# Start-up weight split moved partly to ScalarE with per-chunk hand-off, and LayerNorm statistics reordered in the VectorE slot

A Trainium2 kernel in raw Bass, reviewed for correctness before it was run.

## The reference

~~~python
import numpy as np
import jax
import jax.numpy as jnp
def _softmax(x, axis=-1):
    return jax.nn.softmax(x, axis=axis)
def _gelu(x):
    return jax.nn.gelu(x, approximate=True)
def _silu(x):
    return jax.nn.silu(x)
def _sigmoid(x):
    return jax.nn.sigmoid(x)
def _layernorm(x, axis=-1, eps=1e-05):
    m = jnp.mean(x, axis=axis, keepdims=True)
    v = jnp.var(x, axis=axis, keepdims=True)
    return (x - m) / jnp.sqrt(v + eps)
def _scatter_add(tgt, idx, src, axis=0):
    return tgt.at[idx].add(src)
def _segment_sum(src, seg, n):
    return jax.ops.segment_sum(src, seg, n)
kernel_name = 'mk_adj_resnorm_d1_adj_r2_bd756d'
def setup_inputs(seed: int=0):
    np.random.seed(seed)
    _w = jnp.asarray
    def _rec_inputs():
        import jax
        import jax.numpy as jnp
        _gk = jax.random.key(seed)
        x = -0.0001538 + 1 * jax.random.normal(jax.random.fold_in(_gk, 1), (64, 128, 384), jnp.float32)
        _a = jax.random.bernoulli(jax.random.fold_in(_gk, 2), 0.0625, (64, 128, 128))
        _a = jnp.logical_or(_a, jnp.swapaxes(_a, -1, -2))
        _a = jnp.logical_or(_a, jnp.eye(128, dtype=bool))
        _af = _a.astype(jnp.float32)
        _af = _af * jax.random.uniform(jax.random.fold_in(_gk, 3), (64, 128, 128), jnp.float32, 0.05, 0.999992)
        adj = _af
        return (x, adj)
    x, adj = _rec_inputs()
    def _L0_gnn_setup():
        import jax, jax.numpy as jnp
        import numpy as np
        B, N, D, H = (8, 512, 384, 12)
        HD = D // H
        def _split_heads(x):
            b, n, _ = x.shape
            return x.reshape(b, n, H, HD).transpose(0, 2, 1, 3)
        key = jax.random.key(seed)
        ks = jax.random.split(key, 10)
        input_graph = jax.random.normal(ks[0], (B, N, D), dtype=jnp.float32)
        u = jax.random.uniform(ks[1], (B, N, N), dtype=jnp.float32)
        keep = jax.random.uniform(ks[2], (B, N, N)) < 0.15
        adj = jnp.where(keep, u, 0.0)
        s = 1.0 / np.sqrt(D)
        Wq = jax.random.normal(ks[3], (D, D), dtype=jnp.float32) * s
        bq = jnp.zeros((D,), dtype=jnp.float32)
        Wk = jax.random.normal(ks[4], (D, D), dtype=jnp.float32) * s
        bk = jnp.zeros((D,), dtype=jnp.float32)
        Wv = jax.random.normal(ks[5], (D, D), dtype=jnp.float32) * s
        bv = jnp.zeros((D,), dtype=jnp.float32)
        beta = jnp.asarray(0.1, dtype=jnp.float32)
        return {'input_graph': input_graph, 'adj': adj, 'Wq': Wq, 'bq': bq, 'Wk': Wk, 'bk': bk, 'Wv': Wv, 'bv': bv, 'beta': beta}
    _L0_gnn_all = _L0_gnn_setup()
    _L0_gnn_in = {k: v for k, v in _L0_gnn_all.items() if k in ('Wq', 'bq', 'Wk', 'bk', 'Wv', 'bv', 'beta')}
    del _L0_gnn_all
    return {'x': x, 'adj': adj, 'L0_gnn_Wq': _L0_gnn_in['Wq'], 'L0_gnn_bq': _L0_gnn_in['bq'], 'L0_gnn_Wk': _L0_gnn_in['Wk'], 'L0_gnn_bk': _L0_gnn_in['bk'], 'L0_gnn_Wv': _L0_gnn_in['Wv'], 'L0_gnn_bv': _L0_gnn_in['bv'], 'L0_gnn_beta': _L0_gnn_in['beta']}
def reference(x, adj, L0_gnn_Wq, L0_gnn_bq, L0_gnn_Wk, L0_gnn_bk, L0_gnn_Wv, L0_gnn_bv, L0_gnn_beta):
    import jax
    import jax.numpy as jnp
    def _L0_gnn_ref(input_graph, adj, Wq, bq, Wk, bk, Wv, bv, beta):
        import jax, jax.numpy as jnp
        import numpy as np
        B, N, D, H = (8, 512, 384, 12)
        HD = D // H
        def _split_heads(x):
            b, n, _ = x.shape
            return x.reshape(b, n, H, HD).transpose(0, 2, 1, 3)
        q = _split_heads(input_graph @ Wq + bq)
        k = _split_heads(input_graph @ Wk + bk)
        v = _split_heads(input_graph @ Wv + bv)
        scores = jnp.einsum('bhqd,bhkd->bhqk', q, k) / jnp.sqrt(jnp.asarray(HD, input_graph.dtype))
        adj_e = adj[:, None, :, :]
        scores = scores + beta * adj_e
        scores = jnp.where(adj_e > 0, scores, jnp.asarray(-9000000000000000.0, scores.dtype))
        probs = jax.nn.softmax(scores, axis=-1)
        out = jnp.einsum('bhqk,bhkd->bhqd', probs, v)
        return out.transpose(0, 2, 1, 3).reshape(input_graph.shape[0], input_graph.shape[1], D)
    x = _layernorm(x + _L0_gnn_ref(x, adj, L0_gnn_Wq, L0_gnn_bq, L0_gnn_Wk, L0_gnn_bk, L0_gnn_Wv, L0_gnn_bv, L0_gnn_beta), axis=-1)
    return x
_drawn_inputs = setup_inputs
def setup_inputs(seed=0):
    import zlib
    import numpy as np
    out = dict(_drawn_inputs(seed))
    spreads = {'L0_gnn_bq': (0.0, 0.274), 'L0_gnn_bk': (0.0, 0.8), 'L0_gnn_bv': (0.0, 0.1)}
    factors = {}
    for name, (base, spread) in spreads.items():
        noise = np.random.default_rng([zlib.crc32(name.encode()), seed]).standard_normal(out[name].shape)
        drawn = base * np.exp(spread * noise) if base else spread * noise
        out[name] = jnp.asarray(drawn.astype(out[name].dtype))
    for name, factor in factors.items():
        out[name] = (out[name] * factor).astype(out[name].dtype)
    return out
~~~

## The kernel before

This version passed the check below.

~~~python
from contextlib import ExitStack
import concourse.bass as bass
from concourse import mybir
F32 = mybir.dt.float32
F32R = mybir.dt.float32r
ACT = mybir.ActivationFunctionType
ALU = mybir.AluOpType
AX_X = mybir.AxisListType.X
MASKED = -9000000000000000.0
EPS = 1e-5
def graph_attention(nc, xT, x, adj, wq, wk, wv, bq, bk, bv, beta, identity, out):
    B, N, D = x.shape
    P = 128
    H = 12
    HD = D // H
    C = D // P
    J = H // C
    PAIRS = B // 2
    W2 = 2 * N
    SCALE = float(HD) ** -0.5
    LOOPED = (1, PAIRS // 2 - 1)
    with ExitStack() as ctx:
        def sb(name, shape, dt=F32):
            return ctx.enter_context(nc.sbuf_tensor(name, shape, dt))
        def sem(name):
            return ctx.enter_context(nc.semaphore(name))
        w_raw = sb("w_raw", [P, 3, C, D])
        w_hi = sb("w_hi", [P, 3, C, D], F32R)
        w_lo = sb("w_lo", [P, 3, C, D], F32R)
        ident = sb("ident", [P, P])
        bq_col = sb("bq_col", [P, C])
        bqs_col = sb("bqs_col", [P, C])
        bk_col = sb("bk_col", [P, C])
        bv_row = sb("bv_row", [P, D])
        beta_col = sb("beta_col", [P, 1])
        power = sb("power", [P, 1])
        eps = sb("eps", [P, 1])
        warm = sb("warm", [P, 1])
        xT_raw = [sb(f"xT_raw{i}", [P, C, W2]) for i in range(2)]
        xT_hi = [sb(f"xT_hi{i}", [P, C, W2], F32R) for i in range(2)]
        xT_lo = [sb(f"xT_lo{i}", [P, C, W2], F32R) for i in range(2)]
        qT = [sb(f"qT{i}", [P, C, W2]) for i in range(2)]
        kT = [sb(f"kT{i}", [P, C, W2]) for i in range(2)]
        v = [sb(f"v{i}", [P, 2, D]) for i in range(2)]
        adj_raw = [sb(f"adj_raw{i}", [P, 2, N]) for i in range(2)]
        mask_neg = sb("mask_neg", [P, 2, N])
        mask_pos = sb("mask_pos", [P, 2, N])
        mask = [sb(f"mask{i}", [P, 2, N]) for i in range(2)]
        logits = [sb(f"logits{i}", [P, J, C, N]) for i in range(2)]
        neg_max = [sb(f"neg_max{i}", [P, H]) for i in range(2)]
        probs = [sb(f"probs{i}", [P, J, C, N]) for i in range(2)]
        row_sum = [sb(f"row_sum{i}", [P, J, C]) for i in range(4)]
        probsT = [sb(f"probsT{i}", [P, J, C, N]) for i in range(2)]
        attT = [sb(f"attT{i}", [P, C, N]) for i in range(2)]
        inv_sum = sb("inv_sum", [P, J, C])
        attended = sb("attended", [P, D])
        x_nat = [sb(f"x_nat{i}", [P, 2, D]) for i in range(2)]
        x_bv = [sb(f"x_bv{i}", [P, 2, D]) for i in range(2)]
        y = [sb(f"y{i}", [P, D]) for i in range(2)]
        stats = sb("stats", [P, 6])
        mean_var = [sb(f"mean_var{i}", [P, 2]) for i in range(2)]
        var_eps = sb("var_eps", [P, 1])
        rstd = [sb(f"rstd{i}", [P, 1]) for i in range(2)]
        normed = [sb(f"normed{i}", [P, 2, D]) for i in range(2)]
        ps_score = ctx.enter_context(nc.psum_tensor("ps_score", [P, J, 512], F32))
        ps_proj = ctx.enter_context(nc.psum_tensor("ps_proj", [P, 2, 512], F32))
        ps_attT = ctx.enter_context(nc.psum_tensor("ps_attT", [P, 512], F32))
        ps_att = ctx.enter_context(nc.psum_tensor("ps_att", [P, 512], F32))
        w_loaded = sem("w_loaded")
        const_loaded = sem("const_loaded")
        xT_loaded = [sem(f"xT_loaded{i}") for i in range(2)]
        x_loaded = [sem(f"x_loaded{i}") for i in range(2)]
        adj_loaded = [sem(f"adj_loaded{i}") for i in range(2)]
        out_stored = [sem(f"out_stored{i}") for i in range(2)]
        w_hi_ready = sem("w_hi_ready")
        w_ready = sem("w_ready")
        bqs_ready = sem("bqs_ready")
        power_ready = sem("power_ready")
        xhi_ready = sem("xhi_ready")
        xT_ready = sem("xT_ready")
        mneg_ready = sem("mneg_ready")
        mask_ready = sem("mask_ready")
        xbv_ready = sem("xbv_ready")
        proj_done = sem("proj_done")
        qk_copied = sem("qk_copied")
        v_copied = sem("v_copied")
        scores_done = sem("scores_done")
        logits_ready = sem("logits_ready")
        max_ready = sem("max_ready")
        probs_ready = sem("probs_ready")
        turned_a = sem("turned_a")
        turned_b = sem("turned_b")
        probsT_a = sem("probsT_a")
        probsT_b = sem("probsT_b")
        attT_done = sem("attT_done")
        attT_copied = sem("attT_copied")
        att_done = sem("att_done")
        inv_ready = sem("inv_ready")
        att_scaled = sem("att_scaled")
        y_ready = sem("y_ready")
        stats_ready = sem("stats_ready")
        meanvar_ready = sem("meanvar_ready")
        var_ready = sem("var_ready")
        rstd_ready = sem("rstd_ready")
        normed_ready = sem("normed_ready")
        def graph_exists(p, s, back):
            return not isinstance(p, int) or 0 <= 2 * p + s - back < B
        def pair_exists(p):
            return not isinstance(p, int) or p < PAIRS
        block = ctx.enter_context(nc.Block())
        @block.sync
        def _(sp):
            def load_xT(p, par):
                sp.dma_start(xT_raw[par][:], xT[bass.ds(p, 1)].rearrange("a p c n -> p (a c) n"))\
                    .then_inc(xT_loaded[par], 16)
            def load_x(p, par):
                sp.dma_start(x_nat[par][:], x[bass.ds(2 * p, 2)].rearrange("b n d -> n b d"))\
                    .then_inc(x_loaded[par], 16)
            def load_adj(p, par):
                sp.dma_start(adj_raw[par][:], adj[bass.ds(2 * p, 2)].rearrange("b n m -> n b m"))\
                    .then_inc(adj_loaded[par], 16)
            def pair(p, par):
                if pair_exists(p):
                    if not isinstance(p, int) or p >= 2:
                        sp.wait_ge(xbv_ready, p - 1)
                    load_x(p, par)
                if pair_exists(p + 2):
                    sp.wait_ge(mask_ready, p + 1)
                    load_adj(p + 2, par)
                if pair_exists(p + 3):
                    sp.wait_ge(xT_ready, p + 2)
                    load_xT(p + 3, 1 - par)
                if graph_exists(p, 0, 4):
                    sp.wait_ge(normed_ready, 2 * p - 2)
                    sp.dma_start(out[bass.ds(2 * p - 4, 2)].rearrange("b n d -> n b d"), normed[par][:])\
                        .then_inc(out_stored[par], 16)
            sp.dma_start(w_raw[:, 0], wq.rearrange("(c p) n -> p c n", p=P)).then_inc(w_loaded, 16)
            load_xT(0, 0)
            sp.dma_start(w_raw[:, 1], wk.rearrange("(c p) n -> p c n", p=P)).then_inc(w_loaded, 16)
            sp.dma_start(w_raw[:, 2], wv.rearrange("(c p) n -> p c n", p=P)).then_inc(w_loaded, 16)
            load_xT(1, 1)
            load_adj(0, 0)
            load_adj(1, 1)
            sp.wait_ge(xT_ready, 1)
            load_xT(2, 0)
            pair(0, 0)
            pair(1, 1)
            with sp.Fori(LOOPED[0], LOOPED[1] - 1) as quad:
                pair(2 * quad, 0)
                pair(2 * quad + 1, 1)
            for p in range(PAIRS - 4, PAIRS + 2):
                pair(p, p % 2)
            for par in range(2):
                sp.wait_ge(out_stored[par], 16 * PAIRS // 2)
        @block.tensor
        def _(pe):
            def scores(p, par, s):
                pe.wait_ge(qk_copied, 6 * p + 6)
                if graph_exists(p, s, 2):
                    pe.wait_ge(probsT_a, 2 * p + s - 1)
                    pe.wait_ge(probsT_b, 2 * p + s - 1)
                elif graph_exists(p, s, 1):
                    pe.wait_ge(logits_ready, 2 * p + s)
                for c in range(C):
                    for j in range(J):
                        rows = slice(HD * j, HD * j + HD)
                        mm = pe.matmul(ps_score[:, j, c * N:(c + 1) * N], qT[par][rows, c, s * N:(s + 1) * N],
                                       kT[par][rows, c, s * N:(s + 1) * N], start=True, stop=True)
                mm.then_inc(scores_done, 1)
            def turn_back(p, par, s):
                pe.wait_ge(attT_copied, 2 * p + s - 1)
                if graph_exists(p, s, 3):
                    pe.wait_ge(att_scaled, 2 * p + s - 2)
                for c in range(C):
                    mm = pe.transpose(ps_att[:, c * P:(c + 1) * P], attT[s][:, c, :], ident[:])
                mm.then_inc(att_done, 1)
            def turn_probs(p, s):
                pe.wait_ge(probs_ready, 2 * p + s)
                if graph_exists(p, s, 0):
                    pe.wait_ge(logits_ready, 2 * p + s + 1)
                for j in range(J):
                    for c in range(C):
                        mm = pe.transpose(ps_score[:, j, c * N:(c + 1) * N], probs[1 - s][:, j, c, :], ident[:])
                    if j == J // 2 - 1:
                        mm.then_inc(turned_a, 1)
                mm.then_inc(turned_b, 1)
            def attend(p, par, s):
                pe.wait_ge(probsT_a, 2 * p + s)
                pe.wait_ge(probsT_b, 2 * p + s)
                if graph_exists(p, s, 2):
                    pe.wait_ge(attT_copied, 2 * p + s - 1)
                if s:
                    pe.wait_ge(v_copied, 2 * p + 2)
                v_of = v[par] if s else v[1 - par]
                for c in range(C):
                    for j in range(J):
                        h = J * c + j
                        mm = pe.matmul(ps_attT[HD * j:HD * j + HD, c * N:(c + 1) * N],
                                       v_of[:, 1 - s, h * HD:(h + 1) * HD], probsT[1 - s][:, j, c, :],
                                       start=True, stop=True)
                mm.then_inc(attT_done, 1)
            def project(p, par, u):
                if u == 0:
                    pe.wait_ge(xT_ready, p + 1)
                if isinstance(p, int) and p == 0:
                    pe.wait_ge(w_ready, u // 3 + 1)
                if u >= 2:
                    pe.wait_ge(qk_copied, 6 * p + u - 1)
                elif not isinstance(p, int) or p > 0:
                    pe.wait_ge(v_copied, 2 * p - 1 + u)
                passes = ((w_hi, xT_hi), (w_lo, xT_hi), (w_hi, xT_lo))
                n = 0
                for c in range(C):
                    for w_half, x_half in passes:
                        if u < 6:
                            m = u % C
                            mm = pe.matmul(ps_proj[:, u % 2, 0:W2], w_half[:, u // C, c, m * P:(m + 1) * P],
                                           x_half[par][:, c, :], start=(n == 0), stop=(n == 3 * C - 1))
                        else:
                            mm = pe.matmul(ps_proj[:, u % 2, 0:D], x_half[par][:, c, (u - 6) * N:(u - 5) * N],
                                           w_half[:, 2, c, :], start=(n == 0), stop=(n == 3 * C - 1))
                        n += 1
                mm.then_inc(proj_done, 1)
            def slot(p, par, s):
                if graph_exists(p, s, 0):
                    scores(p, par, s)
                if graph_exists(p, s, 2):
                    turn_back(p, par, s)
                for half in range(2):
                    if pair_exists(p + 1):
                        project(p + 1, 1 - par, 4 * s + 2 * half)
                        project(p + 1, 1 - par, 4 * s + 2 * half + 1)
                    if graph_exists(p, s, 1):
                        if half == 0:
                            turn_probs(p, s)
                        else:
                            attend(p, par, s)
            for u in range(8):
                project(0, 0, u)
            pe.wait_ge(const_loaded, 16 * 5)
            for p in range(2):
                for s in range(2):
                    slot(p, p % 2, s)
            with pe.Fori(*LOOPED) as quad:
                for par in range(2):
                    for s in range(2):
                        slot(2 * quad + par, par, s)
            for p in range(PAIRS - 2, PAIRS + 1):
                for s in range(2):
                    slot(p, p % 2, s)
        @block.scalar
        def _(act):
            def exps(p, par, s, back, first, last):
                t = (s + back) % 2
                if first == 0:
                    act.wait_ge(max_ready, 2 * p + s - back + 1)
                    if graph_exists(p, s, back + 2):
                        act.wait_ge(turned_b, 2 * p + s - back - 1)
                for i in range(first, last):
                    j, c = i // C, i % C
                    e = act.activation(probs[t][:, j, c, :], logits[t][:, j, c, :], ACT.Exp,
                                       bias=neg_max[t][:, i:i + 1],
                                       accum_out=row_sum[(2 * par + s - back) % 4][:, j, c:c + 1])
                if last == H:
                    e.then_inc(probs_ready, 1)
            def copy_qk(p, par, u):
                act.wait_ge(proj_done, 8 * p + u + 1)
                if u == 0 and (not isinstance(p, int) or p >= 2):
                    act.wait_ge(scores_done, 2 * p - 2)
                dst, bias, scale = (qT, bqs_col, SCALE) if u < C else (kT, bk_col, 1.0)
                act.activation(dst[par][:, u % C, :], ps_proj[:, u % 2, 0:W2], ACT.Identity,
                               bias=bias[:, u % C:u % C + 1], scale=scale).then_inc(qk_copied, 1)
            def copy_probsT(p, s):
                act.wait_ge(turned_a, 2 * p + s)
                if graph_exists(p, s, 3):
                    act.wait_ge(attT_done, 2 * p + s - 2)
                act.copy(probsT[1 - s][:, 0:J // 2].rearrange("p j c n -> p j (c n)"),
                         ps_score[:, 0:J // 2, 0:D]).then_inc(probsT_a, 1)
            def slot(p, par, s):
                units = range(4 * s, min(4 * s + 4, 6)) if pair_exists(p + 1) else ()
                if graph_exists(p, s, 1):
                    exps(p, par, s, 1, 8, H)
                for u in units[0:2]:
                    copy_qk(p + 1, 1 - par, u)
                if graph_exists(p, s, 1):
                    copy_probsT(p, s)
                if graph_exists(p, s, 0):
                    exps(p, par, s, 0, 0, 4)
                for u in units[2:3]:
                    copy_qk(p + 1, 1 - par, u)
                if graph_exists(p, s, 0):
                    exps(p, par, s, 0, 4, 6)
                for u in units[3:4]:
                    copy_qk(p + 1, 1 - par, u)
                if graph_exists(p, s, 0):
                    exps(p, par, s, 0, 6, 8)
            act.wait_ge(const_loaded, 16 * 5)
            act.mul(bqs_col[:], bq_col[:], SCALE).then_inc(bqs_ready, 1)
            act.wait_ge(bqs_ready, 1)
            act.activation(warm[:], bqs_col[:, 0:1], ACT.Exp)
            for u in range(6):
                copy_qk(0, 0, u)
            for p in range(2):
                for s in range(2):
                    slot(p, p % 2, s)
            with act.Fori(*LOOPED) as quad:
                for par in range(2):
                    for s in range(2):
                        slot(2 * quad + par, par, s)
            for p in range(PAIRS - 2, PAIRS + 1):
                for s in range(2):
                    slot(p, p % 2, s)
        @block.vector
        def _(dve):
            def count(p, n):
                return n * p
            def split_w(i):
                dve.wait_ge(w_loaded, 16 * 3)
                dve.tensor_copy(w_hi[:, i], w_raw[:, i]).then_inc(w_hi_ready, 1)
                dve.wait_ge(w_hi_ready, i + 1)
                dve.tensor_tensor(w_lo[:, i], w_raw[:, i], w_hi[:, i], ALU.subtract).then_inc(w_ready, 1)
            def split_x(p, par, n):
                dve.wait_ge(xT_loaded[par], 16 * n)
                if not isinstance(p, int) or p >= 2:
                    dve.wait_ge(proj_done, 8 * p - 8)
                dve.tensor_copy(xT_hi[par][:], xT_raw[par][:]).then_inc(xhi_ready, 1)
                dve.wait_ge(xhi_ready, p + 1)
                dve.tensor_tensor(xT_lo[par][:], xT_raw[par][:], xT_hi[par][:], ALU.subtract)\
                    .then_inc(xT_ready, 1)
            def make_mask(p, par, n):
                dve.wait_ge(adj_loaded[par], 16 * n)
                dve.tensor_scalar(mask_neg[:], adj_raw[par][:], 0.0, MASKED, ALU.is_le, ALU.mult)
                dve.tensor_scalar(mask_pos[:], adj_raw[par][:], 0.0, beta_col[:], ALU.max, ALU.mult)\
                    .then_inc(mneg_ready, 1)
                dve.wait_ge(mneg_ready, p + 1)
                dve.tensor_tensor(mask[par][:], mask_neg[:], mask_pos[:], ALU.add).then_inc(mask_ready, 1)
            def make_logits(p, par, s):
                b = 2 * p + s
                dve.wait_ge(scores_done, b + 1)
                if s == 0:
                    dve.wait_ge(mask_ready, p + 1)
                if graph_exists(p, s, 2):
                    dve.wait_ge(probs_ready, b - 1)
                of_graph = mask[par][:, s, :].unsqueeze(1).unsqueeze(1).broadcast_to([P, J, C, N])
                if graph_exists(p, s, 3):
                    dve.wait_ge(stats_ready, b - 2)
                dve.tensor_tensor(logits[s][:], ps_score[:, :, 0:D].rearrange("p j (c n) -> p j c n", c=C),
                                  of_graph, ALU.add).then_inc(logits_ready, 1)
                if graph_exists(p, s, 3):
                    dve.bn_aggr(mean_var[1 - s][:], stats[:]).then_inc(meanvar_ready, 1)
                dve.wait_ge(logits_ready, b + 1)
                dve.tensor_reduce(neg_max[s][:], logits[s][:].rearrange("p j c n -> p (j c) n"), AX_X, ALU.max,
                                  negate=True).then_inc(max_ready, 1)
            def copy_probsT(p, s):
                dve.wait_ge(turned_b, 2 * p + s)
                if graph_exists(p, s, 3):
                    dve.wait_ge(attT_done, 2 * p + s - 2)
                dve.tensor_copy(probsT[1 - s][:, J // 2:J].rearrange("p j c n -> p j (c n)"),
                                ps_score[:, J // 2:J, 0:D]).then_inc(probsT_b, 1)
            def copy_v(p, par, g):
                dve.wait_ge(proj_done, 8 * p + 7 + g)
                if not isinstance(p, int) or p >= 2:
                    dve.wait_ge(attT_done, 2 * p - 2)
                dve.tensor_copy(v[par][:, g, :], ps_proj[:, g, 0:D]).then_inc(v_copied, 1)
            def copy_attT(p, s):
                dve.wait_ge(attT_done, 2 * p + s)
                if graph_exists(p, s, 3):
                    dve.wait_ge(att_done, 2 * p + s - 2)
                dve.tensor_copy(attT[1 - s][:].rearrange("p c n -> p (c n)"), ps_attT[:, 0:D])\
                    .then_inc(attT_copied, 1)
            def residual(p, par, s):
                n = 2 * p + s - 2
                t = 1 - s
                dve.wait_ge(probs_ready, n)
                dve.reciprocal(inv_sum[:], row_sum[(2 * par + s - 3) % 4][:]).then_inc(inv_ready, 1)
                dve.wait_ge(inv_ready, n)
                dve.wait_ge(att_done, n)
                dve.tensor_tensor(attended[:].rearrange("p (c j d) -> p c j d", c=C, j=J),
                                  ps_att[:, 0:D].rearrange("p (c j d) -> p c j d", c=C, j=J),
                                  inv_sum[:].rearrange("p j c -> p c j").unsqueeze(3).broadcast_to([P, C, J, HD]),
                                  ALU.mult).then_inc(att_scaled, 1)
                dve.wait_ge(att_scaled, n)
                dve.wait_ge(xbv_ready, p if s else p - 1)
                if graph_exists(p, s, 5):
                    dve.wait_ge(normed_ready, n - 2)
                x_of = x_bv[1 - par] if s else x_bv[par]
                dve.tensor_tensor(y[t][:], attended[:], x_of[:, 1 - s, :], ALU.add).then_inc(y_ready, 1)
                dve.wait_ge(y_ready, n)
                dve.bn_stats(stats[:], y[t][:]).then_inc(stats_ready, 1)
            def normalize(p, par, s, stored):
                n = 2 * p + s - 3
                dve.wait_ge(rstd_ready, n)
                if s == 0 and stored is not None:
                    dve.wait_ge(out_stored[par], 16 * stored)
                dve.tensor_scalar(normed[par][:, s, :], y[s][:], mean_var[s][:, 0:1], rstd[s][:, 0:1],
                                  ALU.subtract, ALU.mult).then_inc(normed_ready, 1)
            def slot(p, par, s, quad):
                if graph_exists(p, s, 4):
                    stored = quad - 1 if not isinstance(p, int) or p >= 4 else None
                    normalize(p, par, s, stored)
                if graph_exists(p, s, 3):
                    residual(p, par, s)
                if graph_exists(p, s, 0):
                    make_logits(p, par, s)
                elif graph_exists(p, s, 3):
                    dve.wait_ge(stats_ready, 2 * p + s - 2)
                    dve.bn_aggr(mean_var[1 - s][:], stats[:]).then_inc(meanvar_ready, 1)
                if graph_exists(p, s, 1):
                    copy_probsT(p, s)
                if s == 0:
                    if pair_exists(p + 2):
                        split_x(p + 2, par, quad + 2)
                else:
                    if pair_exists(p + 1):
                        copy_v(p + 1, 1 - par, 0)
                        make_mask(p + 1, 1 - par, quad + 1 + par)
                        copy_v(p + 1, 1 - par, 1)
                if graph_exists(p, s, 1):
                    copy_attT(p, s)
            split_w(0)
            split_x(0, 0, 1)
            split_w(1)
            split_w(2)
            split_x(1, 1, 1)
            dve.wait_ge(const_loaded, 16 * 5)
            make_mask(0, 0, 1)
            copy_v(0, 0, 0)
            copy_v(0, 0, 1)
            for p in range(2):
                for s in range(2):
                    slot(p, p % 2, s, p // 2)
            with dve.Fori(*LOOPED) as quad:
                for par in range(2):
                    for s in range(2):
                        slot(2 * quad + par, par, s, quad)
            for p in range(PAIRS - 2, PAIRS + 2):
                for s in range(2):
                    slot(p, p % 2, s, p // 2)
        @block.gpsimd
        def _(pool):
            def add_bv(p, par, n):
                pool.wait_ge(x_loaded[par], 16 * n)
                if not isinstance(p, int) or p >= 2:
                    pool.wait_ge(y_ready, 2 * p - 2)
                pool.tensor_tensor(x_bv[par][:], x_nat[par][:], bv_row[:].unsqueeze(1).broadcast_to([P, 2, D]),
                                   ALU.add).then_inc(xbv_ready, 1)
            def make_rstd(p, s):
                n = 2 * p + s - 2
                t = 1 - s
                pool.wait_ge(meanvar_ready, n)
                pool.tensor_tensor(var_eps[:], mean_var[t][:, 1:2], eps[:], ALU.add).then_inc(var_ready, 1)
                pool.wait_ge(var_ready, n)
                if graph_exists(p, s, 5):
                    pool.wait_ge(normed_ready, n - 2)
                pool.tensor_tensor(rstd[t][:], var_eps[:], power[:], ALU.pow).then_inc(rstd_ready, 1)
            def slot(p, par, s, quad):
                if s == 0 and pair_exists(p - 1) and (not isinstance(p, int) or p >= 1):
                    add_bv(p - 1, 1 - par, quad + par)
                if graph_exists(p, s, 3):
                    make_rstd(p, s)
            pool.memset(eps[:], EPS)
            pool.memset(power[:], -0.5).then_inc(power_ready, 1)
            pool.dma_start(ident[:], identity).then_inc(const_loaded, 16)
            pool.dma_start(bq_col[:], bq).then_inc(const_loaded, 16)
            pool.dma_start(bk_col[:], bk).then_inc(const_loaded, 16)
            pool.dma_start(bv_row[:], bv.to_broadcast([P, D])).then_inc(const_loaded, 16)
            pool.dma_start(beta_col[:], beta.to_broadcast([P, 1])).then_inc(const_loaded, 16)
            pool.wait_ge(power_ready, 1)
            pool.wait_ge(const_loaded, 16 * 5)
            for p in range(2):
                for s in range(2):
                    slot(p, p % 2, s, p // 2)
            with pool.Fori(*LOOPED) as quad:
                for par in range(2):
                    for s in range(2):
                        slot(2 * quad + par, par, s, quad)
            for p in range(PAIRS - 2, PAIRS + 2):
                for s in range(2):
                    slot(p, p % 2, s, p // 2)
def kernel(x, adj, L0_gnn_Wq, L0_gnn_bq, L0_gnn_Wk, L0_gnn_bk, L0_gnn_Wv, L0_gnn_bv, L0_gnn_beta):
    import numpy as np
    import concourse.bacc as bacc
    from concourse.bass_utils import run_bass_kernel_spmd
    B, N, D = x.shape
    C = D // 128
    x = np.ascontiguousarray(x)
    arrays = {
        "xT": np.ascontiguousarray(x.reshape(B // 2, 2, N, C, 128).transpose(0, 4, 3, 1, 2)
                                   .reshape(B // 2, 128, C, 2 * N)),
        "x": x,
        "adj": np.ascontiguousarray(adj),
        "wq": np.ascontiguousarray(L0_gnn_Wq),
        "wk": np.ascontiguousarray(L0_gnn_Wk),
        "wv": np.ascontiguousarray(L0_gnn_Wv),
        "bq": np.ascontiguousarray(np.asarray(L0_gnn_bq).reshape(C, 128).T),
        "bk": np.ascontiguousarray(np.asarray(L0_gnn_bk).reshape(C, 128).T),
        "bv": np.ascontiguousarray(np.asarray(L0_gnn_bv).reshape(1, D)),
        "beta": np.ascontiguousarray(np.asarray(L0_gnn_beta).reshape(1, 1)),
        "identity": np.eye(128, dtype=np.float32),
    }
    nc = bacc.Bacc("TRN2", target_bir_lowering=False, num_devices=1)
    args = [nc.dram_tensor(f"in_{n}", a.shape, mybir.dt.from_np(a.dtype), kind="ExternalInput").ap()
            for n, a in arrays.items()]
    out = nc.dram_tensor("out", (B, N, D), mybir.dt.float32, kind="ExternalOutput").ap()
    graph_attention(nc, *args, out)
    r = run_bass_kernel_spmd(nc, [{f"in_{n}": a for n, a in arrays.items()}], core_ids=[0])
    return r.results[0]["out"]
~~~

## The change

The change shortens the start-up and the VectorE critical path. Each weight matrix gets its own load semaphore, ScalarE rounds each 128-row chunk to float32r, VectorE computes the low half chunk by chunk, and the first projections start as chunks arrive. In each steady-state slot, the logits add is issued before `bn_stats`, so PE is released earlier. `bn_aggr` moves behind the `probsT` copy.

~~~diff
--- before.py
+++ after.py
@@ -65,9 +65,9 @@
         ps_score = ctx.enter_context(nc.psum_tensor("ps_score", [P, J, 512], F32))
         ps_proj = ctx.enter_context(nc.psum_tensor("ps_proj", [P, 2, 512], F32))
         ps_attT = ctx.enter_context(nc.psum_tensor("ps_attT", [P, 512], F32))
         ps_att = ctx.enter_context(nc.psum_tensor("ps_att", [P, 512], F32))
-        w_loaded = sem("w_loaded")
+        w_loaded = [sem(f"w_loaded_{n}") for n in "qkv"]
         const_loaded = sem("const_loaded")
         xT_loaded = [sem(f"xT_loaded{i}") for i in range(2)]
         x_loaded = [sem(f"x_loaded{i}") for i in range(2)]
         adj_loaded = [sem(f"adj_loaded{i}") for i in range(2)]
@@ -133,12 +133,11 @@
                 if graph_exists(p, 0, 4):
                     sp.wait_ge(normed_ready, 2 * p - 2)
                     sp.dma_start(out[bass.ds(2 * p - 4, 2)].rearrange("b n d -> n b d"), normed[par][:])\
                         .then_inc(out_stored[par], 16)
-            sp.dma_start(w_raw[:, 0], wq.rearrange("(c p) n -> p c n", p=P)).then_inc(w_loaded, 16)
             load_xT(0, 0)
-            sp.dma_start(w_raw[:, 1], wk.rearrange("(c p) n -> p c n", p=P)).then_inc(w_loaded, 16)
-            sp.dma_start(w_raw[:, 2], wv.rearrange("(c p) n -> p c n", p=P)).then_inc(w_loaded, 16)
+            for i, w in enumerate((wq, wk, wv)):
+                sp.dma_start(w_raw[:, i], w.rearrange("(c p) n -> p c n", p=P)).then_inc(w_loaded[i], 16)
             load_xT(1, 1)
             load_adj(0, 0)
             load_adj(1, 1)
             sp.wait_ge(xT_ready, 1)
@@ -201,17 +200,17 @@
                 mm.then_inc(attT_done, 1)
             def project(p, par, u):
                 if u == 0:
                     pe.wait_ge(xT_ready, p + 1)
-                if isinstance(p, int) and p == 0:
-                    pe.wait_ge(w_ready, u // 3 + 1)
                 if u >= 2:
                     pe.wait_ge(qk_copied, 6 * p + u - 1)
                 elif not isinstance(p, int) or p > 0:
                     pe.wait_ge(v_copied, 2 * p - 1 + u)
                 passes = ((w_hi, xT_hi), (w_lo, xT_hi), (w_hi, xT_lo))
                 n = 0
                 for c in range(C):
+                    if isinstance(p, int) and p == 0:
+                        pe.wait_ge(w_ready, C * (u // 3) + c + 1)
                     for w_half, x_half in passes:
                         if u < 6:
                             m = u % C
                             mm = pe.matmul(ps_proj[:, u % 2, 0:W2], w_half[:, u // C, c, m * P:(m + 1) * P],
@@ -293,8 +292,12 @@
                 for u in units[3:4]:
                     copy_qk(p + 1, 1 - par, u)
                 if graph_exists(p, s, 0):
                     exps(p, par, s, 0, 6, 8)
+            for i in range(3):
+                act.wait_ge(w_loaded[i], 16)
+                for c in range(C):
+                    act.copy(w_hi[:, i, c], w_raw[:, i, c]).then_inc(w_hi_ready, 1)
             act.wait_ge(const_loaded, 16 * 5)
             act.mul(bqs_col[:], bq_col[:], SCALE).then_inc(bqs_ready, 1)
             act.wait_ge(bqs_ready, 1)
             act.activation(warm[:], bqs_col[:, 0:1], ACT.Exp)
@@ -314,12 +317,12 @@
         def _(dve):
             def count(p, n):
                 return n * p
             def split_w(i):
-                dve.wait_ge(w_loaded, 16 * 3)
-                dve.tensor_copy(w_hi[:, i], w_raw[:, i]).then_inc(w_hi_ready, 1)
-                dve.wait_ge(w_hi_ready, i + 1)
-                dve.tensor_tensor(w_lo[:, i], w_raw[:, i], w_hi[:, i], ALU.subtract).then_inc(w_ready, 1)
+                for c in range(C):
+                    dve.wait_ge(w_hi_ready, C * i + c + 1)
+                    dve.tensor_tensor(w_lo[:, i, c], w_raw[:, i, c], w_hi[:, i, c], ALU.subtract)\
+                        .then_inc(w_ready, 1)
             def split_x(p, par, n):
                 dve.wait_ge(xT_loaded[par], 16 * n)
                 if not isinstance(p, int) or p >= 2:
                     dve.wait_ge(proj_done, 8 * p - 8)
@@ -341,15 +344,12 @@
                     dve.wait_ge(mask_ready, p + 1)
                 if graph_exists(p, s, 2):
                     dve.wait_ge(probs_ready, b - 1)
                 of_graph = mask[par][:, s, :].unsqueeze(1).unsqueeze(1).broadcast_to([P, J, C, N])
-                if graph_exists(p, s, 3):
-                    dve.wait_ge(stats_ready, b - 2)
                 dve.tensor_tensor(logits[s][:], ps_score[:, :, 0:D].rearrange("p j (c n) -> p j c n", c=C),
                                   of_graph, ALU.add).then_inc(logits_ready, 1)
-                if graph_exists(p, s, 3):
-                    dve.bn_aggr(mean_var[1 - s][:], stats[:]).then_inc(meanvar_ready, 1)
-                dve.wait_ge(logits_ready, b + 1)
+            def make_max(p, s):
+                dve.wait_ge(logits_ready, 2 * p + s + 1)
                 dve.tensor_reduce(neg_max[s][:], logits[s][:].rearrange("p j c n -> p (j c) n"), AX_X, ALU.max,
                                   negate=True).then_inc(max_ready, 1)
             def copy_probsT(p, s):
                 dve.wait_ge(turned_b, 2 * p + s)
@@ -384,10 +384,11 @@
                 if graph_exists(p, s, 5):
                     dve.wait_ge(normed_ready, n - 2)
                 x_of = x_bv[1 - par] if s else x_bv[par]
                 dve.tensor_tensor(y[t][:], attended[:], x_of[:, 1 - s, :], ALU.add).then_inc(y_ready, 1)
-                dve.wait_ge(y_ready, n)
-                dve.bn_stats(stats[:], y[t][:]).then_inc(stats_ready, 1)
+            def statistics(p, s):
+                dve.wait_ge(y_ready, 2 * p + s - 2)
+                dve.bn_stats(stats[:], y[1 - s][:]).then_inc(stats_ready, 1)
             def normalize(p, par, s, stored):
                 n = 2 * p + s - 3
                 dve.wait_ge(rstd_ready, n)
                 if s == 0 and stored is not None:
@@ -401,13 +402,18 @@
                 if graph_exists(p, s, 3):
                     residual(p, par, s)
                 if graph_exists(p, s, 0):
                     make_logits(p, par, s)
-                elif graph_exists(p, s, 3):
+                if graph_exists(p, s, 3):
+                    statistics(p, s)
+                if graph_exists(p, s, 0):
+                    make_max(p, s)
+                if graph_exists(p, s, 3):
                     dve.wait_ge(stats_ready, 2 * p + s - 2)
-                    dve.bn_aggr(mean_var[1 - s][:], stats[:]).then_inc(meanvar_ready, 1)
                 if graph_exists(p, s, 1):
                     copy_probsT(p, s)
+                if graph_exists(p, s, 3):
+                    dve.bn_aggr(mean_var[1 - s][:], stats[:]).then_inc(meanvar_ready, 1)
                 if s == 0:
                     if pair_exists(p + 2):
                         split_x(p + 2, par, quad + 2)
                 else:
@@ -416,10 +422,10 @@
                         make_mask(p + 1, 1 - par, quad + 1 + par)
                         copy_v(p + 1, 1 - par, 1)
                 if graph_exists(p, s, 1):
                     copy_attT(p, s)
+            split_x(0, 0, 1)
             split_w(0)
-            split_x(0, 0, 1)
             split_w(1)
             split_w(2)
             split_x(1, 1, 1)
             dve.wait_ge(const_loaded, 16 * 5)
~~~

## The check

The check is the build for the chip, then a run in the instruction-level simulator with its race detector on. The run must end, and the outputs must be finite and agree with the reference within bounds. The ways it can end:

A. it passes
B. a data race: two accesses to the same memory (SBUF, PSUM or DRAM) that nothing orders, a PSUM bank conflict among them
C. a semaphore race: a wait that different increments can meet, or an increment or clear that is not ordered with a wait and can change what the wait sees
D. deadlock or hang: instructions wait on each other for ever, whether the build finds the cycle, the simulator stops, or the run times out
E. NaN or inf turns up in an output or on the way
F. wrong values: finite, but they differ from the reference by more than the check allows
G. a read of memory that was never written or still holds another tile's data, or an access out of bounds
H. the build refuses the kernel: no space, an operand or instruction that the hardware rules do not allow, or a check of the builder such as low-precision accumulation
I. the chip stops the program with an error

## The review, before the run

**Weight path.** Each matrix's DMA writes `w_raw[:, i]` and increments its own `w_loaded[i]`, so a wait for 16 has one possible source. ScalarE runs `act.wait_ge(w_loaded[i], 16)`, then three copies into `w_hi[:, i, c]`, giving 9 increments of `w_hi_ready` in (i, c) order.

VectorE waits `C * i + c + 1`, at most 9, then reads `w_raw` and `w_hi`. It has no direct wait on the weight DMA. The order DMA, ScalarE wait, ScalarE copy, `w_hi_ready`, VectorE is transitive and sufficient.

**PE's use of the weights.** `split_w` runs for i = 0, 1, 2, so `w_ready` also ends at 9. PE waits `C * (u // 3) + c + 1`. At u = 0 this is 1, 2, 3; at u = 6 and 7 it is 7, 8, 9. The operand index is `u // C` with C = 3, or the literal 2 for u >= 6, so each wait names the chunk it reads. `w_hi` is covered because `w_ready` follows `w_hi_ready`. Later pairs need no wait, since PE has already passed 9. A wait between matmuls of one accumulation group leaves its start/stop flags untouched.

**Start-up deadlock.** ScalarE's new prologue waits only on DMAs that SP issues before its first wait. VectorE waits on `xT_loaded[0]`, then on ScalarE. PE at u = 2 needs `qk_copied` 1, which ScalarE reaches after its copies and `const_loaded`; neither depends on PE. There is no cycle.

**Float32r from ScalarE.** This is the least trusted place. `act.copy` now writes an F32R tile where VectorE `tensor_copy` did. The output dtype is still F32R, and `w_lo` is the residual against the stored `w_hi`, so a rounding difference is absorbed. Per the ScalarE page of the Trainium skill, copy is filler in every table set, so no function is missing.

**VectorE slot k = 2p + s.** The order is now normalize, residual, logits add, `bn_stats`, max, wait `stats_ready`, `probsT` copy, `bn_aggr`.
- `y`: `statistics` still waits `y_ready` k-2 before `bn_stats`. That wait also protects `attended` from the next slot's write.
- `stats` read: `dve.wait_ge(stats_ready, 2 * p + s - 2)` stands before `bn_aggr`; the copy between them does not matter.
- `stats` reuse: `bn_stats` at k overwrites what `bn_aggr` read at k-1. `normalize` at k waits `rstd_ready` k-3. GpSimd raises that after `meanvar_ready` k-3, which is `bn_aggr` of slot k-1. At k = 3 there is no earlier reader.
- `mean_var[1 - s]`: its last VectorE reader is `normalize` at k-1, which raises `normed_ready` to k-4. `residual` waits `normed_ready` n-2 = k-4. GpSimd's older read is ordered by `rstd_ready`.
- `logits` and `neg_max`: `probs_ready` b-1 is waited before both writes, and `make_max` waits `logits_ready` 2p+s+1.

**Steady-state deadlock.** `bn_aggr` now sits behind `turned_b` k. PE's transposes need ScalarE's exps of graph k-1 and `logits_ready` k+1, already issued by VectorE in slot k. PE's `att_scaled` k-2 comes from the residual earlier in that slot. None needs `meanvar_ready` of slot k. GpSimd runs `add_bv` before `make_rstd`, so `x_bv` does not wait behind the moved aggregation.

**Ends of the loops.** B = 64, so statistics and aggregation run for k = 3..66, giving 64 increments each of `stats_ready` and `meanvar_ready`. In slots 64 to 66 the logits and max drop out, but `statistics`, its wait and `bn_aggr` remain. Slot 67 only normalizes.

**PSUM, space and shapes.** The eight banks and their waits are unchanged: PE reuses `ps_score` after `logits_ready` or both `probsT` copies, and `ps_att` after `att_scaled`. Two more semaphores are below the 256 on the core, of which some are reserved. The chunk slices are [128, 384] on both sides, every chunk is written before use, and no SBUF is added.

Chances: A 90%, B 3%, C 1%, D 1%, E 0.5%, F 1.5%, G 0.5%, H 2%, I 0.5%.

Forecast: A

## The result

The version passed the check.

## Why

The version passed, so the run shows no race that the detector sees, no deadlock and no value outside the bounds. The reasons below come from reading the code. No variant with a part left out was run.

**One semaphore per weight load.** The three weight DMAs may be in flight together. Each has its own `w_loaded[i]`, so `act.wait_ge(w_loaded[i], 16)` can be met only by its own matrix. With one shared semaphore and waits of 16, 32 and 48, early completions of a later load could fill the count. The Trainium skill's DMA page (DMA: Bandwidth & Descriptors) describes that hazard. The old code avoided it by waiting for all 48.

**VectorE reads `w_raw` without waiting for the DMA.** It waits for `w_hi_ready`, `C * i + c + 1`. ScalarE raises that semaphore only after its own wait on the load and its copy of the same chunk. The order is indirect but complete, and the detector accepted it.

**PE starts on chunks.** `w_ready` now counts to 9, and the wait is `C * (u // 3) + c + 1`. At u = 3, the first K unit, it waits for 4, 5 and 6. Had the old `u // 3 + 1` stayed, u = 3 would have waited for only 2 while `w_lo[:, 1, 0]` arrives with increment 4. PE could then have read a chunk not yet written.

**ScalarE writes the float32r half.** The tile and its dtype are the same as before. `w_lo` is `w_raw` minus the `w_hi` actually stored, so the residual absorbs most of a different rounding. The pass shows that the build accepts this copy and that the result stays in bounds.

**The one `stats` tile.** Number slots k = 2p + s. `bn_aggr` of slot k-1 reads `stats` late in that slot, and `bn_stats` of slot k overwrites it. In between, `normalize` runs `dve.wait_ge(rstd_ready, n)` with n = k-3. GpSimd reaches that count only after `meanvar_ready` k-3, which is the `bn_aggr` of slot k-1. Slot 3 has no earlier reader, and slot 4 already has a `normalize`. In the other direction, `stats_ready` k-2 is waited for before `bn_aggr`.

Dropping that wait when the old branch was split would have left a same-engine read-after-write with no semaphore to order it; in slots 65 and 66 not even another VectorE instruction stands between the two. The Trainium skill's page VectorE: DVE Perf Modes says the drain does not make such a read safe.

**`y` and `attended`.** The `y_ready` wait moved with `bn_stats` into `statistics`, still before the read. `logits` and its add share no buffer with `y`, so the add can stand between them.

**The later `bn_aggr`.** It now follows the wait for `turned_b` k. PE's transposes for that count need `probs_ready` k and `logits_ready` k+1. The latter is issued earlier in the same VectorE slot, and `probs_ready` k rests on `max_ready` k from slot k-1. Nothing on that path needs `meanvar_ready` of slot k, so no cycle closes. Had `copy_probsT` been moved ahead of `make_logits`, VectorE would have waited on PE while PE waited for `logits_ready` k+1 (not run).

**Tail.** Statistics and aggregation sit under `graph_exists(p, s, 3)`, so both still run in slots 64 to 66, where logits and maximum are gone. Each reaches 64.

The evidence does not settle whether the change saves time, nor how close the values are to the bound.

## On a chip

A pass in the simulator leaves open how ScalarE on a chip rounds its output to float32r; nothing shown states that, and the code only limits the effect by subtracting the stored `w_hi`. It also says nothing of real timing, so whether the new order is faster is not run.

## The review in hindsight

The forecast was right. The step that decided it was counting the chain for the reused `stats` tile: "GpSimd raises that after `meanvar_ready` k-3, which is `bn_aggr` of slot k-1". Moving the aggregation later put exactly that reuse at risk, and the review closed it through another engine's semaphore instead of trusting VectorE's program order. The check of `w_ready` at u = 0, 6 and 7 was equally concrete.

Two gaps are small. For `mean_var[1 - s]` it cited the wait on `normed_ready` n-2 without its guard `if graph_exists(p, s, 5)`. That wait is absent at slots 3 and 4. It is harmless because the first `normalize` runs in slot 4, so no `normalize` of an earlier slot has to be waited for, and the one in slot 4 reads `mean_var[0]` while that slot's `bn_aggr` writes `mean_var[1]`.

It also named the float32r copy on ScalarE as the least trusted place but argued only the numerics and the table set. Whether the build would accept that write was left to the 2 percent for H, and no line of code settles it; the pass does.

## What to carry to other kernels

When one wait for several DMAs is split so that work can start earlier, give each load its own semaphore and recompute every count downstream in the new unit, here chunks instead of matrices. When an instruction moves later in a loop body, find the next writer of every tile it reads and count the semaphore chain that still stands between them, including one that passes through another engine. Then check that the waits it now stands behind do not depend on what it produces, and that the guards for the first and last trips moved with it.
